# A change to a kernel

A Trainium2 kernel in raw Bass. Each change is traced through the code before it is run; then its result is given, and at the end why.

## The inputs

The reference program's inputs, by name, type and shape:

~~~text
L0_attn_x: float32 [1, 2048, 256]
L0_attn_w_qkv: float32 [768, 256]
L0_attn_w_out: float32 [256, 256]
L0_ffn_rg_w: float32 [16, 256]
L0_ffn_ru_w: float32 [16, 256]
L0_ffn_extra_scale: float32 [16]
L0_ffn_extra_bias: float32 [16]
L0_ffn_Wg: float32 [16, 176, 256]
L0_ffn_Wu: float32 [16, 176, 256]
L0_ffn_Wd: float32 [16, 256, 176]
L0_ffn_Sg: float32 [352, 256]
L0_ffn_Su: float32 [352, 256]
L0_ffn_Sd: float32 [256, 352]
L0_c: float32 [1, 256]
L0_wmod: float32 [256, 1536]
~~~

## The kernel

This version passes the check below. Parts that the changes do not touch are left out, as marked.

~~~python
from contextlib import ExitStack
import concourse.bass as bass
from concourse import mybir
P = 128
S_LEN, D = 2048, 256
HEADS, DH = 16, 16
CH = 64
KD = D // P
TILES = S_LEN // P
GROUPS = TILES // 2
NE, TOPK, FI = 16, 4, 176
FH = FI // 2
SH_I = 2 * FI
SH_K = -(-SH_I // P)
EPS = 1e-5
SCALE = 1.0 / DH ** 0.5
BIG = 2.0 ** 100
HALF = 2 * DH
VALID = 3 * HALF
MASKS = 2 * (CH - 1)
WIN = 3 * CH
CAP = S_LEN + P
STEPS = (S_LEN * TOPK + NE * (P - 1)) // P
ONE_V = 2 * DH
VC = ONE_V + 1
WIDE = 3
# ... lines 27 to 37 left out
PLACES = TOPK * S_LEN
# ... lines 39 to 46 left out
def plain(eng):
    eng.nop(nofuse=True)
# ... lines 49 to 59 left out
def runs(n, low, high=None):
    return not isinstance(n, int) or (n >= low and (high is None or n <= high))
class Chain:
    def __init__(self, eng, sem, base):
        self.eng, self.sem, self.base, self.k = eng, sem, base, 0
    def mark(self, ins):
        ins.then_inc(self.sem, 1)
        self.k += 1
        return self
    def wait(self, is_plain=False):
        self.eng.wait_ge(self.sem, self.base + self.k)
        if is_plain:
            plain(self.eng)
def three(eng, out, pairs):
    for i, (l_hi, l_lo, r_hi, r_lo) in enumerate(pairs):
        for j, (a, b) in enumerate(((l_hi, r_hi), (l_lo, r_hi), (l_hi, r_lo))):
            mm = eng.matmul(out, a, b, start=(i + j == 0), stop=(i == len(pairs) - 1 and j == 2))
    return mm
# ... lines 78 to 82 left out
        ch.mark(eng.scalar_tensor_tensor(out=a, in0=y, scalar=-0.5, in1=y, op0=ALU.mult, op1=ALU.mult)).wait()
        ch.mark(eng.tensor_tensor(b, a, v, ALU.mult)).wait()
        to = rs[:, :] if i == 2 else y
        ch.mark(eng.scalar_tensor_tensor(out=to, in0=b, scalar=1.5, in1=y, op0=ALU.add, op1=ALU.mult)).wait()
    ch.mark(eng.scalar_tensor_tensor(out=nm[:, :], in0=mv[:, :, 0], scalar=-1.0, in1=rs[:, :], op0=ALU.mult, op1=ALU.mult))
def load_queries(eng, T, g, loaded):
    for r in range(3):
        rows = T["q_scr"][g, r % 2].rearrange("m c (d h) x -> (c d) m (h x)", d=DH)
        eng.dma_start(T["QC"][r * HALF:(r + 1) * HALF].rearrange("p (m h) j x -> p m (h j x)", m=2).bitcast(F32), rows).then_inc(loaded, 16)
def load_keys(eng, T, g, par, m, loaded):
    hs = slice(m * HEADS // 2, (m + 1) * HEADS // 2)
    for r in range(3):
        rows = T["k_scr"][g, r // 2, m].rearrange("c (d h) x -> (c d) (h x)", d=DH)
        eng.dma_start(T["K2"][par][r * HALF:(r + 1) * HALF, hs, :].rearrange("p h x -> p (h x)").bitcast(F32), rows).then_inc(loaded, 16)
def send_rows(eng, T, t, par):
    for k in range(TOPK):
        eng.indirect_dma_start(T["xs_scr"], bass.IndirectOffsetOnAxis(ap=T["slot_u"][:, par, t % 2, k:k + 1], axis=0),
                               T["h2"][:, t, :], None).then_inc(T["disp"][t], 16)
def fill_up(nc, eng, A, T, low, high):
    for e in range(low, high):
        row = eng.value_load(T["pad_i"][0:1, e:e + 1])
        row = nc.s_assert_within(row, 0, NE * CAP, skip_runtime_bounds_check_because="a count of at most 2048 rows")
        eng.dma_start(T["xs_scr"][bass.ds(row, P), :], A["pads"][e * P:(e + 1) * P, :]).then_inc(T["pad_st"], 16)
def load_raw(eng, A, T, low, high, loaded):
    at = slice(low, high)
    eng.dma_start(T["raw"][:, at, 0:W_GU], A["egu"][:, at].rearrange("p e k x -> p e (k x)")).then_inc(loaded, 16)
    eng.dma_start(T["raw"][0:FH, at, W_GU:W_EXP], A["ed"][:, at].rearrange("p e k x -> p e (k x)")).then_inc(loaded, 16)
def project_qkv(nc, A, T, ctx, own):
    def sb(name, shape, dt=F32):
        return ctx.enter_context(nc.sbuf_tensor(name, shape, dt))
    def pb(name, shape):
        return ctx.enter_context(nc.psum_tensor(name, shape, F32))
    def sem(name):
        return own.enter_context(nc.semaphore(name))
    def sems(name, n):
        return [sem(f"{name}{i}") for i in range(n)]
    ident, iota_e, mod, VW, K2, MM = [T[x] for x in ("ident", "iota_e", "mod", "VW", "K2", "MM")]
# ... lines 120 to 129 left out
    c_tmp = sb("c_tmp", [P, 4, KD])
    c_col = sb("c_col", [P, KD, P])
    wmod = lent(KD, 6 * D)
    ones_f = sb("ones_f", [P, P])
    gate_a = sb("gate_a", [P, D])
    g_tmp = sb("g_tmp", [P, 3, D])
    w_raw = lent(KD, 4 * D)
    w_hl = sb("w_hl", [P, KD, 2, 3 * D], F32R)
    r_raw = sb("r_raw", [P, KD, 2 * NE])
    mk_raw = sb("mk_raw", [MASKS + 1, 2, P])
    tri_raw = sb("tri_raw", [P, 2, P])
    x_in = lent(2, 2, D)
    ln_st = sb("ln_st", [P, 2, 6])
    ln_mv = sb("ln_mv", [P, 2, 2])
    ln_nw = sb("ln_nw", [P, 4, 2])
    ln_rs = sb("ln_rs", [P, 2])
    ln_nm = sb("ln_nm", [P, 2])
    xn = lent(2, D)
# ... lines 148 to 155 stand in the diff
    c_ld, wm_ld, w_ld, k_ld, e_ld = sem("c_ld"), sems("wm_ld", 2), sem("w_ld"), sem("k_ld"), sem("e_ld")
# ... lines 157 to 168 stand in the diff
        body(0, 0, 0)
        with eng.Fori(0, GROUPS // 2 - 2) as i:
            body(2 * i + 1, 1, i)
            body(2 * i + 2, 0, i + 1)
        for g in range(GROUPS - 3, GROUPS):
            body(g, g % 2, g // 2)
    @block.sync
    def _(eng):
        eng.dma_start(c_in[:, :], A["c"]).then_inc(c_ld, 16)
        def load_in(tiles, par):
            for j, n in enumerate(tiles):
                for c in range(2):
                    src = x_t[n, c] if not isinstance(n, int) or n >= 0 else (A["x"][0:CH, :], x_t[TILES - 1, 0])[c]
                    eng.dma_start(x_in[c * CH:(c + 1) * CH, par, j, :], src).then_inc(xin_ld[par], 16)
        load_in((-1, -1), 1)
        eng.dma_start(wmod[:, :, 0:2 * D], A["wmod"][:, :, 0:2 * D]).then_inc(wm_ld[0], 16)
        load_in((0, 1), 0)
        eng.dma_start(ident[:, :], A["ident"]).then_inc(k_ld, 16)
        eng.dma_start(tri_raw[:, :, :], A["tris"]).then_inc(k_ld, 16)
        eng.dma_start(mk_raw[:, :, :], A["masks"]).then_inc(k_ld, 16)
        eng.dma_start(iota_e[:, :, :], A["iotas"]).then_inc(k_ld, 16)
        eng.dma_start(T["half"][:, :], A["halves"]).then_inc(k_ld, 16)
        eng.dma_start(T["ids"][:, :], A["ids"]).then_inc(z_st, 16)
        eng.dma_start(T["steps_c"][:, :], A["steps"]).then_inc(z_st, 16)
        eng.wait_ge(ln1_act, 2)
        load_in((2, 3), 1)
        eng.wait_ge(ln1_act, 4)
        load_in((4, 5), 0)
        def group(g, u, i):
            if runs(g, 0, GROUPS - 4):
                eng.wait_ge(ln1_act, 2 * g + 6)
                plain(eng)
                load_in((2 * g + 6, 2 * g + 7), 1 - u)
# ... lines 202 to 216 stand in the diff
        eng.wait_ge(z_st, 32)
    @block.scalar
    def _(eng):
        for j, w in enumerate(("wq", "wk", "wv", "wo")):
            eng.dma_start(w_raw[:, :, j * D:(j + 1) * D], A[w]).then_inc(w_ld, 16)
        eng.dma_start(wmod[:, :, 2 * D:6 * D], A["wmod"][:, :, 2 * D:6 * D]).then_inc(wm_ld[1], 16)
        eng.dma_start(r_raw[:, :, 0:NE], A["rg"]).then_inc(e_ld, 16)
        eng.dma_start(r_raw[:, :, NE:2 * NE], A["ru"]).then_inc(e_ld, 16)
        eng.dma_start(esc[:, 0, :], A["escale"].partition_broadcast(P)).then_inc(e_ld, 16)
        eng.dma_start(esc[:, 1, :], A["ebias"].partition_broadcast(P)).then_inc(e_ld, 16)
        eng.wait_ge(c_ld, 16)
        eng.activation(c_tmp[:, 0, :], c_in[:, :], ACT.Exp, scale=-1.0).then_inc(c_exp, 1)
        def normalise_x(g, par):
            eng.wait_ge(ln1_dve, L1_OPS * (g + 2))
            if runs(g, 0):
                eng.wait_ge(ln1_mod, g + 1)
            for j in range(2):
                eng.activation(xn[:, j, :], x_in[:, par, j, :], ACT.Identity, bias=ln_nm[:, j:j + 1],
                               scale=ln_rs[:, j:j + 1]).then_inc(ln1_act, 1)
        def h_hi(g, par, tiles):
            eng.wait_ge(th1_mm, g + 2)
# ... lines 238 to 244 stand in the diff
        normalise_x(-1, 1)
        normalise_x(0, 0)
        eng.wait_ge(w_ld, 64)
        eng.activation(w_hl[:, :, 0, :], w_raw[:, :, 0:3 * D], ACT.Copy).then_inc(w_hi, 1)
        h_hi(-1, 1, (1,))
# ... lines 250 to 269 stand in the diff
        for_groups(eng, group)
    @block.gpsimd
    def _(eng):
        for i in range(2):
            eng.memset(K2[i][VALID:VALID + 1, :, :].bitcast(F32), 0.0).then_inc(valid_set, 1)
        eng.wait_ge(valid_set, 2)
        eng.memset(K2[0][VALID:VALID + 1, :, 0:CH].bitcast(F32), -BIG).then_inc(valid_set, 1)
        eng.memset(T["QC"][VALID:VALID + 1, :, :, :].bitcast(F32), 1.0).then_inc(valid_set, 1)
        eng.wait_ge(valid_set, 4)
        def modulate(g):
            eng.wait_ge(ln1_act, 2 * g + 4)
            if runs(g, 0):
                eng.wait_ge(h1_ready, g + 1)
            eng.tensor_tensor(h_t[:, :, :], xn[:, :, :], mod[:, 1:2, :].broadcast_to([P, 2, D]), ALU.mult).then_inc(ln1_mod, 1)
            eng.wait_ge(ln1_mod, g + 2)
            if runs(g, 0):
                eng.wait_ge(th1_mm, g + 1)
            eng.tensor_tensor(h[:, :, :], h_t[:, :, :], mod[:, 0:1, :].broadcast_to([P, 2, D]), ALU.add).then_inc(h1_ready, 1)
# ... lines 288 to 294 stand in the diff
            last = b[:, :, 2 * CH:3 * CH]
            eng.tensor_scalar(a[:, :, 0:CH], last.bitcast(F32), 1.0, None, ALU.mult).then_inc(carry, 1)
        eng.wait_ge(mod_cp, 2)
        modulate(-1)
# ... lines 299 to 315 stand in the diff
        ch.mark(eng.reciprocal(c_tmp[:, 2, :], c_tmp[:, 1, :])).wait()
        ch.mark(eng.tensor_tensor(c_tmp[:, 3, :], c_in[:, :], c_tmp[:, 2, :], ALU.mult)).wait()
        for k in range(KD):
            eng.tensor_scalar(c_col[:, k, :], ones_f[:, :], c_tmp[:, 3, k:k + 1], None, ALU.mult).then_inc(c_col_done, 1)
        def stats(g, par, count):
            ch = Chain(eng, ln1_dve, L1_OPS * (g + 1))
            eng.wait_ge(xin_ld[par], 64 * count)
            if runs(g, 0):
                eng.wait_ge(ln1_act, 2 * g + 2)
                ch.wait()
            plain(eng)
            for j in range(2):
                ch.mark(eng.bn_stats(ln_st[:, j, :], x_in[:, par, j, :]))
            ch.wait(True)
            for j in range(2):
                ch.mark(eng.bn_aggr(ln_mv[:, j, :], ln_st[:, j, :]))
            ch.wait()
            inverse_std(eng, ch, ln_mv, ln_nw, ln_rs, ln_nm)
            assert ch.k == L1_OPS
        def h_lo(g, par, tiles):
            v = TH[par][:, :].rearrange("p (j k c q) -> p j k c q", j=2, k=KD, c=2)
            eng.wait_ge(hT_hi, 2 * g + 3)
            for j in tiles:
                eng.tensor_tensor(hT[:, par, :, 1, :, CH * (1 + j):CH * (2 + j)], v[:, j],
                                  f(hT[:, par, :, 0, :, CH * (1 + j):CH * (2 + j)]), ALU.subtract).then_inc(hT_lo, 1)
        stats(-1, 1, 1)
        stats(0, 0, 1)
        eng.wait_ge(mod_mm, 1)
        eng.tensor_scalar(mod[:, 0, :], QB[0][:, 0:D], 1.0, None, ALU.mult).then_inc(mod_cp, 1)
        eng.tensor_scalar(mod[:, 1, :], QB[0][:, D:2 * D], 1.0, None, ALU.add).then_inc(mod_cp, 1)
        eng.wait_ge(w_hi, 1)
        eng.tensor_tensor(w_hl[:, :, 1, :], w_raw[:, :, 0:3 * D], f(w_hl[:, :, 0, :]), ALU.subtract).then_inc(w_lo, 1)
        stats(1, 1, 2)
        h_lo(-1, 1, (1,))
        h_lo(0, 0, (0, 1))
        eng.wait_ge(mod_mm, 3)
        eng.tensor_scalar(mod[:, 2, :], VB[0][:, D:2 * D], 1.0, None, ALU.mult).then_inc(mod_cp, 1)
        eng.tensor_scalar(mod[:, 3, :], VB[1][:, 0:D], 1.0, None, ALU.add).then_inc(mod_cp, 1)
        for i, raw in enumerate((VB[0][:, 0:D], VB[1][:, D:2 * D])):
            ch = Chain(eng, gate_dve, 5 * i)
            if i:
                ch.wait()
            ch.mark(eng.tensor_scalar(g_tmp[:, 2, :], raw, -1.0, 0.25, ALU.mult, ALU.max))
            ch.mark(eng.tensor_scalar(g_tmp[:, 1, :], raw, 0.0, 2.0, ALU.is_ge, ALU.mult)).wait()
# ... lines 360 to 384 stand in the diff
                h_lo(g + 1, 1 - u, (0, 1))
# ... lines 386 to 392 stand in the diff
        stats(2, 0, 2)
        for_groups(eng, group)
    @block.tensor
    def _(eng):
        def modulation(b, bank):
            for k in range(KD):
                mm = eng.matmul(bank[:, :], c_col[:, k, :], wmod[:, k, 2 * D * b:2 * D * (b + 1)], start=(k == 0),
                                stop=(k == KD - 1))
            mm.then_inc(mod_mm, 1)
        def transpose_h(g, par, tiles):
            eng.wait_ge(h1_ready, g + 2)
            if runs(g, 1):
                eng.wait_ge(hT_lo, 2 * g - 1)
            for j in tiles:
                for k in range(KD):
# ... lines 408 to 413 stand in the diff
        eng.wait_ge(wm_ld[1], 16)
        modulation(1, VB[0])
        modulation(2, VB[1])
        eng.wait_ge(k_ld, 80)
        transpose_h(-1, 1, (1,))
        transpose_h(0, 0, (0, 1))
        eng.wait_ge(w_lo, 1)
        eng.wait_ge(mod_cp, 2)
        def group(g, u, i):
            eng.wait_ge(hT_lo, 2 * g + 3)
            eng.wait_ge(carry, g + 1)
            for j in range(4):
                if runs(g, 1):
                    eng.wait_ge(qk_lo, 4 * g + j - 3)
                cols = slice((j // 2) * D + (j % 2) * P, (j // 2) * D + (j % 2) * P + P)
                if j < 2:
                    dst = QB[j][:, 0:2 * P].rearrange("p (c x) -> p c x", c=2)
                    src = [[hT[:, u, k, hl, :, CH:WIN] for hl in range(2)] for k in range(KD)]
                else:
                    dst = QB[j][:, 0:2 * WIN]
                    src = [[hT[:, u, k, hl, :, :] for hl in range(2)] for k in range(KD)]
# ... lines 435 to 452 stand in the diff
        return ctx.enter_context(nc.sbuf_tensor(name, shape, dt))
    def pb(name, shape):
        return ctx.enter_context(nc.psum_tensor(name, shape, F32))
    def sem(name):
        return own.enter_context(nc.semaphore(name))
    def sems(name, n):
        return [sem(f"{name}{i}") for i in range(n)]
    ident, iota_e, mod, VW, QC, K2, MM = [T[x] for x in ("ident", "iota_e", "mod", "VW", "QC", "K2", "MM")]
    mask_key, mask_qry, tri, r_hl, esc, wo_hl = [T[x] for x in ("mask_key", "mask_qry", "tri", "r_hl", "esc", "wo_hl")]
    half = T["half"]
    Q2 = [sb(f"Q2_{i}", [VALID + 1, HEADS, 2, CH], F32R) for i in range(4)]
    x_res = sb("x_res", [P, 4, D])
    x1 = T["x1"]
    ln_st = sb("ln2_st", [P, 2, 6])
    ln_mv = sb("ln2_mv", [P, 2, 2])
    ln_nw = sb("ln2_nw", [P, 4, 2])
    ln_rs = sb("ln2_rs", [P, 2])
    ln_nm = sb("ln2_nm", [P, 2])
    neg_m = sb("neg_m", [P, 2, HEADS])
    mT = sb("mT", [HEADS, 2, P], F32R)
# ... lines 473 to 497 left out
    X, Y = pb("X", [P, 512]), pb("Y", [P, 512])
    SB = [pb(f"SB{i}", [P, 512]) for i in range(2)]
    TB = [pb(f"TB{i}", [P, 512]) for i in range(2)]
    O = pb("O", [P, 2, 512])
    first, xres_ld = sem("first"), sems("xres_ld", 4)
    q_ld, keys_ld, q_spread, kv_zero = sem("q_ld"), sems("keys_ld", 2), sem("q_spread"), sem("kv_zero")
    s_mm, s_red, mt_mm, mt_cp = sem("s_mm"), sem("s_red"), sem("mt_mm"), sem("mt_cp")
    mm_ld = sems("mm_ld", 2)
    st_mm, exp_done, pv_mm, nrm = sem("st_mm"), sem("exp_done"), sem("pv_mm"), sem("nrm")
    to_mm, oT_hi, oT_lo, out_mm, res_done = sem("to_mm"), sem("oT_hi"), sem("oT_lo"), sem("out_mm"), sem("res_done")
    ln2_dve, ln2_act, ln2_mod, h2_ready = [sem(x) for x in ("ln2_dve", "ln2_act", "ln2_mod", "h2_ready")]
    th2_mm, h2T_hi, h2T_lo = sem("th2_mm"), sem("h2T_hi"), sem("h2T_lo")
    x1_st, h2_st = sems("x1_st", 4), sems("h2_st", 2)
    r_mm, r_act, r_dve, r_pool, rank_mm, p_dve = [sem(x) for x in ("r_mm", "r_act", "r_dve", "r_pool", "rank_mm", "p_dve")]
    cnt_mm, cnt_cp, tb, col_mm, step_tab = [sem(x) for x in ("cnt_mm", "cnt_cp", "tb", "col_mm", "step_tab")]
# ... lines 513 to 516 left out
    def _(eng):
# ... lines 518 to 521 left out
        def load_res(n, t):
            if runs(n, 4):
                eng.wait_ge(res_done, n - 3)
                plain(eng)
            for c in range(2):
                eng.dma_start(x_res[c * CH:(c + 1) * CH, t, :], x_t[n, c]).then_inc(xres_ld[t], 16)
        def put_max(n, p2):
            eng.wait_ge(mt_cp, n + 1)
            plain(eng)
            if runs(n, 2):
                eng.wait_ge(st_mm, 4 * n - 4)
            eng.dma_start(MM[p2][MASKS:MASKS + 1, :].bitcast(F32).rearrange("o (h x) -> o h x", h=HEADS),
                          mT[:, p2, :].bitcast(F32)).then_inc(mm_ld[p2], 16)
        def keep_x1(n, t):
            eng.wait_ge(res_done, n + 1)
            plain(eng)
            for c in range(2):
                r = c * (S_LEN // 2) + n * CH
                eng.dma_start(T["x1_scr"][r:r + CH, :], x1[c * CH:(c + 1) * CH, t, :]).then_inc(x1_st[t], 16)
        def keep_h2(p, u):
            eng.wait_ge(h2_ready, p + 1)
            plain(eng)
            for c in range(2):
                r = c * (S_LEN // 2) + p * P
                eng.dma_start(T["h2_scr"][r:r + P, :].rearrange("(a q) d -> q a d", a=2),
                              h2[c * CH:(c + 1) * CH, 2 * u:2 * u + 2, 0:D]).then_inc(h2_st[u], 16)
        def queries_in(g):
            eng.wait_ge(q_spread, 4 * g)
            if not isinstance(g, int):
                plain(eng)
            load_queries(eng, T, g, q_ld)
        def keys_in(g, par, m):
            eng.wait_ge(st_mm, 8 * g - 10 if m == 0 else 8 * g - 8)
            plain(eng)
            load_keys(eng, T, g, par, m, keys_ld[m])
        queries_in(1)
        put_max(0, 0)
        def tile(n, t, e, i):
# ... lines 560 to 572 left out
            if isinstance(n, int) and n < 4:
# ... lines 574 to 587 left out
    def _(eng):
        def max_out(n, e, p2):
# ... lines 590 to 592 left out
            eng.activation(mT[:, p2, :], Y[0:HEADS, 0:P], ACT.Copy).then_inc(mt_cp, 1)
        def o_hi(m):
            eng.wait_ge(to_mm, m + 1)
            eng.activation(oT[:, 0, :, :], Y[:, 0:D].rearrange("p (k x) -> p k x", k=KD), ACT.Copy).then_inc(oT_hi, 1)
# ... lines 597 to 603 left out
        def h2_hi(p):
            eng.wait_ge(th2_mm, p + 1)
            eng.activation(h2T[:, 0], X[:, :].rearrange("p (a k x) -> p a k x", a=2, k=KD), ACT.Copy).then_inc(h2T_hi, 1)
# ... lines 607 to 614 left out
        def spread(n, t, c, count):
# ... lines 616 to 619 left out
            eng.activation(Q2[t][:, :, c, :], QC[:, :, t % 2, :], ACT.Copy, scale=half[0:VALID + 1, c:c + 1]).then_inc(q_spread, 1)
# ... lines 621 to 667 left out
    def _(eng):
        eng.nop(nofuse=True).then_inc(r_pool, RP_OPS)
# ... lines 670 to 672 left out
        def modulate(p, u, sent):
# ... lines 674 to 676 left out
            eng.tensor_tensor(h2t[:, :, :], xn2[:, :, :], mod[:, 3:4, :].broadcast_to([P, 2, D]), ALU.mult).then_inc(ln2_mod, 1)
# ... lines 678 to 682 left out
            eng.tensor_tensor(h2[:, 2 * u:2 * u + 2, 0:D], h2t[:, :, :], mod[:, 2:3, :].broadcast_to([P, 2, D]), ALU.add).then_inc(h2_ready, 1)
        def weights(g, n, par):
# ... lines 685 to 687 left out
            c.mark(eng.tensor_tensor(rw[:, 0], rt[:, 7, :, :], esc[:, 0:1, :].broadcast_to([P, 2, NE]), ALU.mult)).wait(True)
# ... lines 689 to 692 left out
            c.mark(eng.tensor_tensor(pl[:, 2], pl[:, 0], T["ids"][:, bass.ds(n, 2)].unsqueeze(2).broadcast_to([P, 2, NE]), ALU.add)).wait()
# ... lines 694 to 697 left out
        def dispatch(g, t, par):
            eng.wait_ge(r_pool, RP_OPS * g + 2 * RP_OPS)
            eng.wait_ge(p_dve, P_OPS * g + P_OPS)
            plain(eng)
            send_rows(eng, T, t, par)
        def tile(n, t, e, i):
            if isinstance(n, int) and n == 2:
                eng.wait_ge(st_mm, 8)
                eng.memset(K2[0][VALID:VALID + 1, :, 0:CH].bitcast(F32), 0.0).then_inc(kv_zero, 1)
# ... lines 707 to 712 left out
            elif n >= 6:
# ... lines 714 to 725 left out
    def _(eng):
# ... lines 727 to 734 left out
        def normalise(m):
# ... lines 736 to 738 left out
            v = O[:, :, 0:8 * VC].rearrange("p b (h x) -> p b h x", x=VC)
            eng.reciprocal(rden[:, :, :], v[:, :, :, ONE_V]).then_inc(nrm, 1)
            eng.wait_ge(nrm, 3 * m + 1)
            for c in range(2):
                r = slice(c * CH, (c + 1) * CH)
                eng.tensor_tensor(o_n[r, :].rearrange("p (b h d) -> p b h d", b=2, h=8), v[r, :, :, c * DH:(c + 1) * DH],
                                  rden[r, :, :].unsqueeze(3).broadcast_to([CH, 2, 8, DH]), ALU.mult).then_inc(nrm, 1)
# ... lines 746 to 756 left out
        def moments(m, tm, p):
# ... lines 758 to 762 left out
            plain(eng)
# ... lines 764 to 776 left out
        def b3(ap):
            return ap.unsqueeze(2).broadcast_to([P, 2, NE])
# ... lines 779 to 791 left out
        def route_probs(g):
# ... lines 793 to 798 left out
            c.mark(eng.tensor_tensor(rt[:, 8, :, :], rt[:, 7, :, :], esc[:, 1:2, :].broadcast_to([P, 2, NE]), ALU.add))
            assert c.k == 4
        def route_choice(g, par):
# ... lines 802 to 810 left out
            c.mark(eng.tensor_tensor(onehot[:, par], pk[:, par, :, 0:TOPK].unsqueeze(3).broadcast_to([P, 2, TOPK, NE]),
                                     iota_e[:, 0:1, :].unsqueeze(1).broadcast_to([P, 2, TOPK, NE]), ALU.is_equal)).wait()
# ... lines 813 to 818 left out
        def take_ranks(g):
# ... lines 820 to 823 left out
            eng.tensor_tensor(rank_f[:, :, :], v, iota_e[:, 1:2, :].broadcast_to([P, 2, NE]), ALU.add).then_inc(p_dve, 1)
        def place(g):
# ... lines 826 to 828 left out
            c.mark(eng.tensor_tensor(ohs[:, :, :, :], onehot[:, par], rank_f[:, :, :].unsqueeze(2).broadcast_to([P, 2, TOPK, NE]),
# ... lines 830 to 836 left out
        def steps_table():
# ... lines 838 to 841 left out
            def over(ap, outer):
                return (ap.unsqueeze(2) if outer else ap.unsqueeze(1)).broadcast_to([P, NE, NE])
# ... lines 844 to 868 left out
        eng.memset(msum[:, 0, 0, :].bitcast(F32), 0.0).then_inc(first, 1)
# ... lines 870 to 925 left out
    def _(eng):
        def keys(par, head, j):
            return K2[par][:, head, CH * j:CH * (j + 2)]
        def queries(t, head):
            return Q2[t][:, head].rearrange("p c x -> p (c x)")
        def scores(n, t, q):
# ... lines 932 to 934 left out
            bank = SB[q % 2]
            eng.matmul(bank[:, :].rearrange("p (h x) -> p h x", h=4), mask_qry[:, :],
                       mask_key[0:MASKS, :].unsqueeze(1).broadcast_to([MASKS, 4, P]), start=True, stop=True)
            for hh in range(4):
                mm = eng.matmul(bank[:, hh * P:(hh + 1) * P], queries(t, 4 * q + hh), keys(par, 4 * q + hh, j),
                                start=False, stop=True, skip_group_check=True)
            mm.then_inc(s_mm, 1)
        def scores_t(n, t, q):
# ... lines 943 to 945 left out
            bank = TB[q % 2]
            eng.matmul(bank[:, :], mask_key[:, :], MM[p2][:, 4 * P * q:4 * P * (q + 1)], start=True, stop=True)
            for hh in range(4):
                mm = eng.matmul(bank[:, hh * P:(hh + 1) * P], keys(par, 4 * q + hh, j), queries(t, 4 * q + hh),
                                start=False, stop=True, skip_group_check=True)
            mm.then_inc(st_mm, 1)
        def weigh(n, q):
            eng.wait_ge(exp_done, 4 * n + q + 1)
            for hh in range(4):
                head = 4 * q + hh
                at = (head % 8) * VC
                mm = eng.matmul(O[:, head // 8, at:at + WIDE * VC], prob[:, q, hh * P:(hh + 1) * P],
                                VW[:, bass.ds(HEADS * n + head, WIDE), :].rearrange("p h x -> p (h x)"), start=True, stop=True)
            mm.then_inc(pv_mm, 1)
        def transpose_max(n, p2):
            eng.wait_ge(s_red, 4 * n + 4)
            eng.transpose(Y[0:HEADS, 0:P], neg_m[:, p2, :], ident[:, :]).then_inc(mt_mm, 1)
        def transpose_o(m):
            eng.wait_ge(nrm, 3 * m + 3)
            for k in range(KD):
                mm = eng.transpose(Y[:, k * P:(k + 1) * P], o_n[:, k * P:(k + 1) * P], ident[:, :])
            mm.then_inc(to_mm, 1)
        def project_out(m):
            eng.wait_ge(oT_lo, m + 1)
            three(eng, Y[:, 0:D], [(oT[:, 0, k, :], oT[:, 1, k, :], wo_hl[:, k, 0, :], wo_hl[:, k, 1, :])
                                   for k in range(KD)]).then_inc(out_mm, 1)
        def transpose_h2(p, u):
            eng.wait_ge(h2_ready, p + 1)
            for a in range(2):
                for k in range(KD):
                    o = (2 * a + k) * P
                    mm = eng.transpose(X[:, o:o + P], h2[:, 2 * u + a, k * P:(k + 1) * P], ident[:, :])
            mm.then_inc(th2_mm, 1)
        def router(g):
            eng.wait_ge(h2T_lo, g + 1)
            for a in range(2):
                mm = three(eng, X[:, a * 2 * NE:(a + 1) * 2 * NE],
                           [(h2T[:, 0, a, k, :], h2T[:, 1, a, k, :], r_hl[:, k, 0, :], r_hl[:, k, 1, :]) for k in range(KD)])
            mm.then_inc(r_mm, 1)
        def ranks(g, par):
            eng.wait_ge(r_dve, R_OPS * g + R_OPS)
            for a in range(2):
                eng.matmul(X[:, a * NE:(a + 1) * NE], tri[:, 0, :], mask_e[:, par, a, :], start=True, stop=False)
                mm = eng.matmul(X[:, a * NE:(a + 1) * NE], tri[:, 1, :], msum[:, par, a, :], start=False, stop=True)
            mm.then_inc(rank_mm, 1)
        eng.nop(nofuse=True).then_inc(rank_mm, 1)
# ... lines 992 to 998 left out
        def tile(n, t, e, i):
# ... lines 1000 to 1036 left out
            if runs(n, 0, TILES - 3):
# ... lines 1038 to 1040 left out
                if isinstance(n, int) and n == 2:
# ... lines 1042 to 1062 left out
        for a in range(2):
            mm = eng.matmul(X[0:1, a * P:(a + 1) * P], entry_c[:, a:a + 1], ident[:, :], start=True, stop=True)
        mm.then_inc(col_mm, 1)
def experts_and_output(nc, A, T, out, ctx, own):
    def sb(name, shape, dt=F32):
        return ctx.enter_context(nc.sbuf_tensor(name, shape, dt))
    def pb(name, shape):
        return ctx.enter_context(nc.psum_tensor(name, shape, F32))
    def sem(name):
        return own.enter_context(nc.semaphore(name))
    def sems(name, n):
        return [sem(f"{name}{i}") for i in range(n)]
# ... lines 1075 to 1096 left out
    XT = [pb(f"XT{i}", [P, 512]) for i in range(2)]
    GU = [pb(f"GU{i}", [P, 512]) for i in range(2)]
    HT = [pb(f"HT{i}", [P, 512]) for i in range(2)]
    YP = [pb(f"YP{i}", [P, 512]) for i in range(2)]
    sgu_ld, sdn_ld, w_last = sem("sgu_ld"), sem("sdn_ld"), sem("w_last")
    w_rest, pad_st = T["w_rest"], T["pad_st"]
    sh_hi, sh_lo, sdn_gb, h_zero = sem("sh_hi"), sem("sh_lo"), sem("sdn_gb"), sem("h_zero")
    w_hi2, gu_lo, dn_lo, dn_lo_v = sem("w_hi2"), sem("gu_lo"), sem("dn_lo"), sem("dn_lo_v")
    xs_ld = sems("xs_ld", 4)
    xt_mm, xT_hi2, xT_lo2 = sem("xt_mm"), sem("xT_hi2"), sem("xT_lo2")
    gu_mm, silu, gated = sem("gu_mm"), sem("silu"), sem("gated")
    ht_mm, aT_hi, aT_lo = sem("ht_mm"), sem("aT_hi"), sem("aT_lo")
    y_mm, y_out, picked = sem("y_mm"), sem("y_out"), sem("picked")
    sent = sems("sent", 2)
    four_ld, add_ld, fold, z_fold = sems("four_ld", TILES // 2), sems("add_ld", 4), sem("fold"), sem("z_fold")
    z_late, final, o_out = sem("z_late"), sem("final"), sem("o_out")
# ... lines 1113 to 1115 left out
    def step_entry(eng, a, s, most):
        value = eng.value_load(step_i[0:1, a, bass.ds(s, 1)])
        return nc.s_assert_within(value, 0, most, skip_runtime_bounds_check_because="the table's entries are bounded where it is made")
    def gu_of(tensor, e, k):
        return tensor[:, bass.ds(e, 1), k * 2 * FI:(k + 1) * 2 * FI].rearrange("p o x -> p (o x)")
    def dn_of(tensor, e, k):
        at = W_GU if tensor is lo else 0
        return tensor[0:FH, bass.ds(e, 1), at + k * D:at + (k + 1) * D].rearrange("p o x -> p (o x)")
# ... lines 1124 to 1127 left out
    def load_add(eng, q):
        at = slice(4 * q, 4 * q + 4)
        eng.dma_start(to_add[:, at, :], T["x1_scr"].rearrange("(p n) d -> p n d", p=P)[:, at, :]).then_inc(add_ld[q], 16)
    def load_planes(eng, g):
        at = slice(2 * g, 2 * g + 2)
        eng.dma_start(planes[:, at], ys[0:PLACES, :].rearrange("(p n k) d -> p n k d", p=P, k=TOPK)[:, at]).then_inc(four_ld[g], 16)
    @block.sync
    def _(eng):
# ... lines 1136 to 1140 left out
        def load_x(s, t):
            if runs(s, 4):
                eng.wait_ge(xt_mm, s - 3)
                plain(eng)
                eng.wait_ge(picked, s - 3)
                plain(eng)
            row = step_entry(eng, 0, s, NE * CAP + 3 * P)
            eng.dma_start(x_st[:, t, :], xs[bass.ds(row, P), :]).then_inc(xs_ld[t], 16)
# ... lines 1149 to 1157 left out
        def step(s, r, i, first, last):
# ... lines 1159 to 1163 left out
        def store_out(g):
            at = slice(2 * g, 2 * g + 2)
# ... lines 1166 to 1170 left out
        for k, g in enumerate(LOADED):
# ... lines 1172 to 1175 left out
    def _(eng):
        def x_hi(w, p2):
# ... lines 1178 to 1180 left out
            eng.activation(xT[:, p2, 0, :, :], XT[p2][:, 0:D].rearrange("p (k x) -> p k x", k=KD), ACT.Copy).then_inc(xT_hi2, 1)
        def gate(w, p2, bank, width):
# ... lines 1183 to 1185 left out
            eng.activation(g_act[:, p2, 0:width], bank[:, 0:width], ACT.Silu).then_inc(silu, 1)
        def a_hi(w, p2, rows, k):
# ... lines 1188 to 1190 left out
            eng.activation(aT[0:rows, p2, 0, 0:k, :], HT[p2][0:rows, 0:k * P].rearrange("p (k x) -> p k x", k=k),
                           ACT.Copy).then_inc(aT_hi, 1)
        def split_hi(e):
            eng.activation(gu_hi[:, e, :], raw[:, e, 0:W_GU], ACT.Copy).then_inc(w_hi2, 1)
            eng.activation(dn_hi[:, e, :], raw[0:FH, e, W_GU:W_EXP], ACT.Copy).then_inc(w_hi2, 1)
        for e in range(AHEAD):
# ... lines 1197 to 1201 left out
            if e == 4:
                eng.wait_ge(sgu_ld, 16)
                eng.activation(sgu_hl[:, :, 0, :, :], sgu_raw[:, :, :, :], ACT.Copy).then_inc(sh_hi, 1)
            if e == 6:
                eng.wait_ge(sdn_gb, 1)
                eng.activation(sdn_hl[:, :, 0, :], sdn_raw[:, :, :], ACT.Copy).then_inc(sh_hi, 1)
        x_hi(0, 0)
        x_hi(1, 1)
        def pick(s, r):
            entry = step_entry(eng, 1, s, NE - 1)
            eng.activation(coef[:, r:r + 1], x_st[:, r % 4, bass.ds(D + entry, 1)], ACT.Copy)
            eng.activation(ids_st[:, r:r + 1], x_st[:, r % 4, bass.ds(IDS + entry, 1)].bitcast(I32), ACT.Copy).then_inc(picked, 1)
        for s in range(2):
            pick(s, s)
        def step(s, r, i, first, last):
# ... lines 1217 to 1219 left out
            if isinstance(s, int) and s == 1:
# ... lines 1221 to 1225 left out
            if isinstance(s, int) and AHEAD + s < NE:
# ... lines 1227 to 1240 left out
    def _(eng):
        for t in (2, 3):
            send_rows(eng, T, t, (GROUPS - 1) % 2)
        for p in range(2):
            for k in range(2):
                first = PLACES + NE * P + (2 * p + k) * P
                eng.dma_start(ys[first:first + P, :], A["pads"][0:P, 0:D]).then_inc(sent[p], 16)
# ... lines 1248 to 1255 left out
        def step(s, r, i, first, last):
            q = r // 2 % 2
            if r % 2 == 0 and runs(s, 4):
                eng.wait_ge(sent[q], 32 * i + 32)
                plain(eng)
            eng.wait_ge(y_out, s + 1)
            plain(eng)
            eng.indirect_dma_start(ys, bass.IndirectOffsetOnAxis(ap=ids_st[:, r:r + 1].bitcast(U32), axis=0), results(r % 8),
# ... lines 1264 to 1268 left out
        for n, g in enumerate(LOADED):
# ... lines 1270 to 1285 left out
    def _(eng):
# ... lines 1287 to 1290 left out
        def a_lo(w, p2, rows, k):
            eng.wait_ge(aT_hi, w + 1)
            eng.tensor_tensor(aT[0:rows, p2, 1, 0:k, :], HT[p2][0:rows, 0:k * P].rearrange("p (k x) -> p k x", k=k),
                              aT[0:rows, p2, 0, 0:k, :].bitcast(F32), ALU.subtract).then_inc(aT_lo, 1)
# ... lines 1295 to 1315 left out
        def add_kept(k, g):
            at = slice(2 * g, 2 * g + 2)
# ... lines 1318 to 1327 left out
        for e in range(AHEAD):
# ... lines 1329 to 1333 left out
            if e == 4:
                eng.wait_ge(sdn_ld, 16)
                eng.tensor_tensor(sdn_raw[:, :, :], sdn_raw[:, :, :],
                                  gb[:, :].unsqueeze(1).broadcast_to([P, SH_K, D]), ALU.mult).then_inc(sdn_gb, 1)
# ... lines 1338 to 1349 left out
        def step(s, r, i, first, last):
# ... lines 1351 to 1357 left out
            if isinstance(s, int) and AHEAD + s < NE:
                gu_low(AHEAD + s)
        for_steps(eng, step, NS)
        for n in range(TILES):
# ... lines 1362 to 1368 left out
            elif n < KEPT + 2:
# ... lines 1370 to 1382 left out
    def _(eng):
        def transpose_x(w, t, count):
            eng.wait_ge(xs_ld[t], 16 * count)
            for k in range(KD):
                mm = eng.transpose(XT[t % 2][:, k * P:(k + 1) * P], x_st[:, t, k * P:(k + 1) * P], ident[:, :])
            mm.then_inc(xt_mm, 1)
        def x_pairs(p2, k):
            return xT[:, p2, 0, k, :], xT[:, p2, 1, k, :]
        def transpose_a(w, p2, rows, blocks):
            eng.wait_ge(gated, w + 1)
            for k in range(blocks):
                mm = eng.transpose(HT[p2][0:rows, k * P:(k + 1) * P], h_act[:, p2, k * rows:(k + 1) * rows], ident[:, :])
            mm.then_inc(ht_mm, 1)
        def shared_gate_up(w, p2):
# ... lines 1397 to 1399 left out
            for u in range(2):
                mm = three(eng, GU[u][:, 0:SH_I], [x_pairs(p2, k) + (sgu_hl[:, k, 0, u, :], sgu_hl[:, k, 1, u, :]) for k in range(KD)])
            mm.then_inc(gu_mm, 1)
        def shared_down(w, p2):
            eng.wait_ge(aT_lo, w + 1)
            three(eng, YP[p2][:, 0:D], [(aT[:, p2, 0, k, :], aT[:, p2, 1, k, :], sdn_hl[:, k, 0, :], sdn_hl[:, k, 1, :])
                                        for k in range(SH_K)]).then_inc(y_mm, 1)
        def gate_up(w, p2, e):
            eng.wait_ge(xT_lo2, w + 1)
            three(eng, GU[p2][:, 0:2 * FI],
                  [x_pairs(p2, k) + (gu_of(gu_hi, e, k), gu_of(lo, e, k)) for k in range(KD)]).then_inc(gu_mm, 1)
        def down(w, p2, e):
            eng.wait_ge(aT_lo, w + 1)
            three(eng, YP[p2][:, 0:D],
# ... lines 1414 to 1420 left out
        def step(s, r, i, first, last):
            w, p2, t = s, r % 2, r % 4
            if isinstance(s, int) and s == 0:
                eng.wait_ge(sh_lo, 1)
            if isinstance(s, int) and s < 3:
                eng.wait_ge(gu_lo, s + 1)
                eng.wait_ge(dn_lo_v, s + 1)
            if isinstance(s, int) and s == 3:
# ... lines 1429 to 1431 left out
            if first:
# ... lines 1433 to 1461 left out
def program(nc, A, out):
    with ExitStack() as keep:
        T = {}
        for name, shape in (("q_scr", (GROUPS, 2, 2, 2, P, P)), ("k_scr", (GROUPS, 2, 2, 2, P, WIN)),
# ... lines 1466 to 1479 left out
        at_v, at_x1 = FIRST * W_EXP, FIRST * W_EXP + (TILES * HEADS + WIDE - 1) * VC
        T["raw"], T["lent"] = raw, flat[:, 0:at_v]
        T["VW"] = flat[:, at_v:at_x1].rearrange("p (h x) -> p h x", x=VC)
        T["x1"] = flat[:, at_x1:at_x1 + 4 * D].rearrange("p (t d) -> p t d", t=4)
        with ExitStack() as shared:
            for name, shape, dt in (("mod", [P, 4, D], F32), ("esc", [P, 2, NE], F32),
                                    ("mask_key", [MASKS + 1, P], F32R), ("mask_qry", [MASKS, P], F32R),
                                    ("tri", [P, 2, P], F32R), ("r_hl", [P, KD, 2, 2 * NE], F32R),
                                    ("wo_hl", [P, KD, 2, D], F32R), ("half", [P, 2], F32),
                                    ("QC", [VALID + 1, HEADS, 2, CH], F32R)):
                T[name] = shared.enter_context(nc.sbuf_tensor(name, shape, dt))
            for name, shape in (("K2", [VALID + 1, HEADS, WIN]),
                                ("MM", [MASKS + 1, HEADS * P])):
# ... lines 1493 to 1503 left out
def constants():
    import numpy as np
    q, r = np.arange(CH), np.arange(CH - 1)
    masks = np.zeros((MASKS + 1, 2, P), np.float32)
    masks[r, 0, r] = 1
    masks[CH - 1 + r, 0, CH + 1 + r] = 1
    masks[MASKS, 0, :] = 1
    hidden = np.concatenate([q[None, :] > r[:, None], q[None, :] <= r[:, None]], 0)
    masks[:MASKS, 1, :] = np.where(np.concatenate([hidden, hidden], 1), -BIG, 0.0)
    tris = np.zeros((P, 2, P), np.float32)
    tris[:, 0, :] = np.triu(np.ones((P, P)), 1)
    tris[:, 1, :] = 1
    halves = (np.arange(P)[:, None] // DH % 2 == np.arange(2)[None, :]).astype(np.float32)
    e = np.arange(NE, dtype=np.float32)
    iotas = np.broadcast_to(np.stack([e, e * CAP]), (P, 2, NE))
    w = np.arange(P)[:, None]
    steps = np.concatenate([w, NE * CAP + P * (w % 4), np.tile(P * e, (P, 1))], 1)
    def rows(first, n):
        r = np.zeros((n, HW), np.float32)
        r[:, IDS:HW] = np.arange(first, first + n, dtype=np.uint32).view(np.float32)[:, None]
        return r
    p = np.arange(P)
    ids = (p // CH * (S_LEN // 2) + p % CH)[:, None] + CH * np.arange(TILES)[None, :]
    return {"pads": rows(PLACES, NE * P), "spare": rows(PLACES + NE * P, 4 * P), "ids": (TOPK * ids).astype(np.float32),
            "steps": steps.astype(np.float32), "ident": np.eye(P, dtype=np.float32), "masks": masks, "tris": tris, "halves": halves,
            "iotas": np.ascontiguousarray(iotas, dtype=np.float32)}
def host_layout(x):
# ... lines 1531 to 1534 left out
    def by_dim(w):
        return np.asarray(w).reshape(2, HEADS // 2, DH, D).transpose(0, 2, 1, 3).reshape(D, D)
# ... lines 1537 to 1546 left out
    return a | constants()
# ... lines 1548 to 1559 left out
~~~

## The check

Each version is built for the chip and then run in the instruction-level simulator with its race detector on. The run must end, and the outputs must be finite and agree with the reference within bounds. A version can fail by a data race, a semaphore race, a deadlock, NaN or inf, wrong values, a read of memory that it has not written, or a refusal by the build. The simulator fills memory that was never written with NaN and refuses most reads of bytes that still belong to an earlier tile. The race detector takes semaphore waits and drains, with what follows from them, as order. Queue order serves between TensorE's matmuls and transposes, except in the row-tile case below; on another engine it does not order a compute instruction's write after an earlier compute instruction's read, whatever the distance. It also counts as data races, when nothing orders them, two engines on one PSUM bank and 32-partition quadrant, reads included; two matmuls from different row tiles of one tiling mode into one bank and quadrant; and two Pool instructions in which different Q7 cores both read or both write the same 16 partitions, the cores being counted from each operand's start partition. A wait on an engine's compute instruction covers its earlier compute instructions. Most reads of SBUF or PSUM bytes last written under another tensor's name are refused, padding included.

## Change 1, to the kernel above

~~~diff
--- before.py
+++ after.py
@@ -148,8 +148,8 @@
     h_t = lent(2, D)
     h = lent(2, D)
     hT = sb("hT", [P, 2, KD, 2, 2, WIN], F32R)
-    q_ev = sb("q_ev", [P, 2, 2, 2 * P], F32R)
-    k_ev = sb("k_ev", [P, 2, 2, 2 * WIN], F32R)
+    q_ev = [sb(f"q_ev{i}", [P, 2, 2, 2 * P], F32R) for i in range(2)]
+    k_ev = [sb(f"k_ev{i}", [P, 2, 2, 2 * WIN], F32R) for i in range(2)]
     TH = [pb(f"TH{i}", [P, 512]) for i in range(2)]
     QB = [pb(f"QB{i}", [P, 512]) for i in range(4)]
     VB = [pb(f"VB{i}", [P, 512]) for i in range(2)]
@@ -157,12 +157,12 @@
     c_exp, c_dve, c_col_done = sem("c_exp"), sem("c_dve"), sem("c_col_done")
     mod_mm, mod_cp, gate_dve = sem("mod_mm"), sem("mod_cp"), sem("gate_dve")
     w_hi, w_lo, wo_dve, wo_hi, wo_lo, cst = [sem(x) for x in ("w_hi", "w_lo", "wo_dve", "wo_hi", "wo_lo", "cst")]
-    valid_set, z_st = sem("valid_set"), sem("z_st")
+    valid_set, z_st, mm_set = sem("valid_set"), sem("z_st"), sem("mm_set")
     xin_ld = sems("xin_ld", 2)
     ln1_dve, ln1_act, ln1_mod, h1_ready = [sem(x) for x in ("ln1_dve", "ln1_act", "ln1_mod", "h1_ready")]
     th1_mm, hT_hi, hT_lo, carry = sem("th1_mm"), sem("hT_hi"), sem("hT_lo"), sem("carry")
     qk_mm, qk_hi, qk_lo, qk_st, qk0_ld = [sem(x) for x in ("qk_mm", "qk_hi", "qk_lo", "qk_st", "qk0_ld")]
-    v_mm, v_ev = sem("v_mm"), sem("v_ev")
+    v_mm, v_ev, v_moved = sem("v_mm"), sem("v_ev"), sem("v_moved")
     block = ctx.enter_context(nc.Block())
     x_t = A["x"].rearrange("(c n q) d -> n c q d", c=2, n=TILES)
     def for_groups(eng, body):
@@ -202,15 +202,9 @@
             eng.wait_ge(qk_lo, 4 * g + 4)
             plain(eng)
             eng.dma_start(q_scr[g].rearrange("l m c p x -> p (l m c) x"),
-                          q_ev[:, :, :, :].rearrange("p l m (c x) -> p (l m c) x", c=2).bitcast(F32)).then_inc(qk_st, 16)
+                          q_ev[u][:, :, :, :].rearrange("p l m (c x) -> p (l m c) x", c=2).bitcast(F32)).then_inc(qk_st, 16)
             eng.dma_start(k_scr[g].rearrange("l m c p x -> p (l m c) x"),
-                          k_ev[:, :, :, :].rearrange("p l m (c x) -> p (l m c) x", c=2).bitcast(F32)).then_inc(qk_st, 16)
-            if isinstance(g, int) and g in (GROUPS - 3, GROUPS - 2):
-                eng.wait_ge(qk_st, 32 * g)
-                if g == GROUPS - 3:
-                    load_queries(eng, T, 0, qk0_ld)
-                for m in range(2):
-                    load_keys(eng, T, g - (GROUPS - 3), g - (GROUPS - 3), m, qk0_ld)
+                          k_ev[u][:, :, :, :].rearrange("p l m (c x) -> p (l m c) x", c=2).bitcast(F32)).then_inc(qk_st, 16)
         for_groups(eng, group)
         eng.wait_ge(qk_st, 32 * GROUPS)
         eng.wait_ge(qk0_ld, 5 * LD)
@@ -238,7 +232,7 @@
             if runs(g, 1):
                 eng.wait_ge(carry, g)
             if runs(g, 2):
-                eng.wait_ge(v_mm, 2 * g - 2)
+                eng.wait_ge(v_mm, g)
             v = TH[par][:, :].rearrange("p (j k c q) -> p j k c q", j=2, k=KD, c=2)
             for j in tiles:
                 eng.activation(hT[:, par, :, 0, :, CH * (1 + j):CH * (2 + j)], v[:, j], ACT.Copy).then_inc(hT_hi, 1)
@@ -250,20 +244,22 @@
         h_hi(0, 0, (0, 1))
         normalise_x(1, 1)
         def group(g, u, i):
-            for j, ev in enumerate((q_ev, q_ev, k_ev, k_ev)):
-                if j == 0 and runs(g, 1):
-                    eng.wait_ge(qk_st, 32 * g)
+            for j, ev in enumerate((q_ev[u], q_ev[u], k_ev[u], k_ev[u])):
+                if j == 0 and runs(g, 2):
+                    eng.wait_ge(qk_st, 32 * g - 32)
+                    plain(eng)
                 eng.wait_ge(qk_mm, 4 * g + j + 1)
                 eng.activation(ev[:, 0, j % 2, :], QB[j][:, 0:ev.shape[3]], ACT.Copy).then_inc(qk_hi, 1)
             if runs(g, 0, GROUPS - 3):
                 normalise_x(g + 2, u)
             if runs(g, 0, GROUPS - 2):
                 h_hi(g + 1, 1 - u, (0, 1))
-            for j in range(2):
-                eng.wait_ge(v_mm, 2 * g + j + 1)
+            first = isinstance(g, int) and g == 0
+            for n, bank in ((0, 1), (1, 0)) if first else ((2 * g + 1, u),):
+                eng.wait_ge(v_mm, n + 1 if first else g + 2)
                 plain(eng)
-                eng.activation(VW[:, bass.ds(HEADS * (2 * g + j), HEADS), 0:2 * DH].rearrange("p h (w d) -> p w h d", w=2),
-                               VB[j][:, :].rearrange("p (w h d) -> p w h d", w=2, h=HEADS), ACT.Copy).then_inc(v_ev, 1)
+                eng.activation(VW[:, bass.ds(HEADS * n, HEADS), 0:2 * DH].rearrange("p h (w d) -> p w h d", w=2),
+                               VB[bank][:, :].rearrange("p (w h d) -> p w h d", w=2, h=HEADS), ACT.Copy).then_inc(v_ev, 1)
             if isinstance(g, int) and g == GROUPS - 3:
                 eng.wait_ge(wo_dve, KD)
                 eng.activation(wo_hl[:, :, 0, :], w_raw[:, :, 3 * D:4 * D], ACT.Copy).then_inc(wo_hi, 1)
@@ -288,7 +284,7 @@
         def carry_on(g, par):
             eng.wait_ge(hT_lo, 2 * g + 1)
             if runs(g, 2):
-                eng.wait_ge(v_mm, 2 * g - 2)
+                eng.wait_ge(v_mm, g)
             plain(eng)
             a = hT[:, par].rearrange("p k l c x -> p (k l c) x")
             b = hT[:, 1 - par].rearrange("p k l c x -> p (k l c) x")
@@ -299,17 +295,42 @@
         modulate(0)
         carry_on(0, 0)
         modulate(1)
+        def move_values(g):
+            def window(n, low):
+                return VW[low:low + CH, bass.ds(HEADS * n, HEADS), :].rearrange("p h x -> p (h x)")
+            eng.wait_ge(v_ev, g + 2)
+            plain(eng)
+            if runs(g, 1):
+                eng.dma_start(window(2 * g, CH), window(2 * g + 1, 0)).then_inc(v_moved, 16)
+            if runs(g, 0, GROUPS - 2):
+                eng.dma_start(window(2 * g + 2, 0), window(2 * g + 1, CH)).then_inc(v_moved, 16)
         def group(g, u, i):
             if runs(g, 0, GROUPS - 2):
                 carry_on(g + 1, 1 - u)
             if runs(g, 0, GROUPS - 3):
                 modulate(g + 2)
+            if runs(g, 1):
+                move_values(g - 1)
+        eng.wait_ge(cst, 2)
         for_groups(eng, group)
+        eng.wait_ge(qk_st, 64)
+        load_queries(eng, T, 0, qk0_ld)
+        for p in range(2):
+            for m in range(2):
+                load_keys(eng, T, p, p, m, qk0_ld)
+        eng.wait_ge(k_ld, 80)
+        for i in range(2):
+            eng.tensor_copy(MM[i][0:MASKS, :].rearrange("p (h x) -> p h x", h=HEADS),
+                            mk_raw[0:MASKS, 1:2, :].broadcast_to([MASKS, HEADS, P])).then_inc(mm_set, 1)
+        move_values(GROUPS - 1)
+        eng.wait_ge(v_moved, 16 * 2 * (GROUPS - 1))
     @block.vector
     def _(eng):
         def f(ap):
             return ap.bitcast(F32)
         eng.memset(ones_f[:, :], 1.0).then_inc(c_dve, 1)
+        eng.memset(VW[:, 0:TILES * HEADS, ONE_V:VC], 1.0).then_inc(cst, 1)
+        eng.memset(VW[:, TILES * HEADS:, :], 0.0).then_inc(cst, 1)
         ch = Chain(eng, c_dve, 1)
         eng.wait_ge(c_exp, 1)
         ch.mark(eng.tensor_scalar(c_tmp[:, 1, :], c_tmp[:, 0, :], 1.0, None, ALU.add)).wait()
@@ -360,25 +381,21 @@
             ch.mark(eng.tensor_tensor(g_tmp[:, 0, :], raw, g_tmp[:, 2, :], ALU.max)).wait()
             eng.scalar_tensor_tensor(out=(gate_a[:, :], T["gb"][:, :])[i], in0=g_tmp[:, 1, :], scalar=-1.0,
                                      in1=g_tmp[:, 0, :], op0=ALU.add, op1=ALU.mult).then_inc(gate_dve, 2)
-        def constants_and_out_weights():
+        def out_weights():
             eng.wait_ge(gate_dve, 5)
             for k in range(KD):
                 eng.tensor_tensor(w_raw[:, k, 3 * D:4 * D], w_raw[:, k, 3 * D:4 * D], gate_a[:, :], ALU.mult).then_inc(wo_dve, 1)
+        def constants():
             eng.wait_ge(k_ld, 80)
             eng.tensor_copy(mask_key[:, :], mk_raw[:, 0, :]).then_inc(cst, 1)
             eng.tensor_copy(mask_qry[:, :], mk_raw[0:MASKS, 1, :]).then_inc(cst, 1)
             eng.tensor_copy(tri[:, :, :], tri_raw[:, :, :]).then_inc(cst, 1)
-            for i in range(2):
-                eng.tensor_copy(MM[i][0:MASKS, :].rearrange("p (h x) -> p h x", h=HEADS),
-                                mk_raw[0:MASKS, 1:2, :].broadcast_to([MASKS, HEADS, P])).then_inc(cst, 1)
-            eng.memset(VW[:, 0:TILES * HEADS, ONE_V:VC], 1.0).then_inc(cst, 1)
-            eng.memset(VW[:, TILES * HEADS:, :], 0.0).then_inc(cst, 1)
             eng.wait_ge(e_ld, 64)
             eng.tensor_copy(r_hl[:, :, 0, :], r_raw[:, :, :]).then_inc(cst, 1)
-            eng.wait_ge(cst, 8)
+            eng.wait_ge(cst, 6)
             eng.tensor_tensor(r_hl[:, :, 1, :], r_raw[:, :, :], f(r_hl[:, :, 0, :]), ALU.subtract).then_inc(cst, 1)
         def group(g, u, i):
-            for j, ev in enumerate((q_ev, q_ev, k_ev, k_ev)):
+            for j, ev in enumerate((q_ev[u], q_ev[u], k_ev[u], k_ev[u])):
                 eng.wait_ge(qk_hi, 4 * g + j + 1)
                 eng.tensor_tensor(ev[:, 1, j % 2, :], QB[j][:, 0:ev.shape[3]], f(ev[:, 0, j % 2, :]), ALU.subtract).then_inc(qk_lo, 1)
             if runs(g, 0, GROUPS - 2):
@@ -386,7 +403,9 @@
             if runs(g, 0, GROUPS - 4):
                 stats(g + 3, 1 - u, i + 3)
             if isinstance(g, int) and g == 0:
-                constants_and_out_weights()
+                out_weights()
+            if isinstance(g, int) and g == GROUPS - 3:
+                constants()
             if isinstance(g, int) and g == GROUPS - 1:
                 eng.wait_ge(wo_hi, 1)
                 eng.tensor_tensor(wo_hl[:, :, 1, :], w_raw[:, :, 3 * D:4 * D], f(wo_hl[:, :, 0, :]), ALU.subtract).then_inc(wo_lo, 1)
@@ -408,6 +427,12 @@
                     o = (2 * j + k) * P
                     mm = eng.transpose(TH[par][:, o:o + P], h[:, j, k * P:(k + 1) * P], ident[:, :])
             mm.then_inc(th1_mm, 1)
+        def values(bank, u, rows):
+            for c in range(2):
+                mm = three(eng, bank[:, c * D:(c + 1) * D],
+                           [(hT[:, u, k, 0, c, rows], hT[:, u, k, 1, c, rows], w_hl[:, k, 0, 2 * D:3 * D], w_hl[:, k, 1, 2 * D:3 * D])
+                            for k in range(KD)])
+            mm.then_inc(v_mm, 1)
         eng.wait_ge(c_col_done, 2)
         eng.wait_ge(wm_ld[0], 16)
         modulation(0, QB[0])
@@ -435,18 +460,14 @@
                 three(eng, dst, [(w_hl[:, k, 0, cols], w_hl[:, k, 1, cols], *src[k]) for k in range(KD)]).then_inc(qk_mm, 1)
             if runs(g, 0, GROUPS - 2):
                 transpose_h(g + 1, 1 - u, (0, 1))
-            for j in range(2):
-                if runs(g, 1):
-                    eng.wait_ge(v_ev, 2 * g + j - 1)
-                elif j == 0:
-                    eng.wait_ge(mod_cp, 4)
-                    eng.wait_ge(gate_dve, 10)
-                win = slice(CH * j, CH * (j + 2))
-                for c in range(2):
-                    mm = three(eng, VB[j][:, c * D:(c + 1) * D],
-                               [(hT[:, u, k, 0, c, win], hT[:, u, k, 1, c, win], w_hl[:, k, 0, 2 * D:3 * D], w_hl[:, k, 1, 2 * D:3 * D])
-                                for k in range(KD)])
-                mm.then_inc(v_mm, 1)
+            if isinstance(g, int) and g == 0:
+                eng.wait_ge(mod_cp, 4)
+                eng.wait_ge(gate_dve, 10)
+            else:
+                eng.wait_ge(v_ev, g)
+            if isinstance(g, int) and g == 0:
+                values(VB[1], u, slice(0, 2 * CH))
+            values(VB[u], u, slice(CH, WIN))
         for_groups(eng, group)
 def attention_and_routing(nc, A, T, ctx, own):
     def sb(name, shape, dt=F32):
~~~

### Trace

1. Hunks in order.
 - `q_ev`/`k_ev` become lists of two buffers.
 - New semaphores `mm_set` and `v_moved`.
 - Sync stores from `q_ev[u]`, `k_ev[u]`. Its early query/key loads, with their `qk_st` wait, are removed.
 - `h_hi` waits `v_mm` at g instead of 2g-2.
 - Scalar's evacuation wait becomes `qk_st >= 32g-32` from g = 2. V evacuation is two windows at g = 0, then one.
 - `carry_on` has the same `v_mm` renumbering.
 - Pool gains `move_values` (SBUF to SBUF DMAs inside VW), the query/key loads, and the MM copies.
 - Vector does the VW memsets first, splits the constants function, and waits `cst` at 6.
 - TensorE computes window 0 in `VB[1]` and window 1 in `VB[0]`, then window 2g+1 in `VB[u]`.

2. V counting. In group 0, `values(VB[1], ...)` makes `v_mm` 1 and `values(VB[u], ...)` makes it 2. Group g then makes it g+2. Scalar takes (0, bank 1) at 1, (1, bank 0) at 2, then `v_mm >= g+2` on `VB[u]`. `v_ev` is g+2 after group g. TensorE at g = 1 waits `v_ev >= 1`, which is window 0 leaving `VB[1]`. At g = 2 it waits for 2, which is window 1 leaving `VB[0]`. At g = 7 it waits for 7, which is group 5 leaving `VB[1]`. Each bank is free before reuse, and only Scalar increments `v_ev`.

3. hT reuse. `h_hi(g)` and `carry_on(g)` overwrite the buffer last read by group g-2, whose matmuls end at `v_mm` = g. For g = 2 that is 2, both of group 0's windows. Matmuls complete in program order, so the QK reads before them are covered too. The new number is exact.

4. Do the moves carry the right rows? Window 2g is hT columns 0:128 and window 2g+1 is columns 64:192. Rows 64:128 of window 2g equal rows 0:64 of window 2g+1. Rows 0:64 of window 2g+2 are the carried columns, rows 64:128 of window 2g+1. Both copies agree with that. Column `ONE_V` is also copied, and is written by the memsets at `cst` 1 and 2. Pool waits `cst, 2` before any move, and Vector makes all the increments in order. Scalar writes columns 0:32 only, disjoint from the memset of column 32. The sources are ready at `v_ev >= g+2`.

5. How many moves are issued? GROUPS is 8. `body(0)` skips the move, since `runs(0, 1)` is false. The Fori has i = 0, 1, so groups 1 to 4, and calls `move_values(g - 1)` with a symbolic argument. `runs` returns true for every non-int. So group 1's trip, logically `move_values(0)`, also issues `window(0, CH) <- window(1, 0)`. The values match what window 0 already holds, and `v_ev >= 2` orders it after Scalar's write, so the data stays right. The count does not: the loop gives 4 × 2 = 8, groups 5, 6, 7 give 6, and `move_values(7)` gives 1. That is 15 DMAs, 240 increments. The closing line is `eng.wait_ge(v_moved, 16 * 2 * (GROUPS - 1))`, which is 224. So it can pass with one DMA's worth of increments outstanding, and not necessarily the last issued DMA's. The VW reads of the next stage lose their order if nothing unseen supplies it.

6. The doubled evacuation buffers. Scalar: `if j == 0 and runs(g, 2): eng.wait_ge(qk_st, 32 * g - 32)`. The intent is that group g-2's two stores have finished reading `q_ev[u]`, `k_ev[u]`. Trip g = 2: the wait is for 32, meaning group 0's stores. Sync issues group 1's stores after `qk_lo >= 8`, which needs Scalar's group 1, and Scalar's group 1 has no `qk_st` wait. Sync itself has no `qk_st` wait between groups. So group 0's and group 1's stores, four DMAs each adding 16 to one semaphore, can be in flight together.

7. Could something force group 0's stores to complete before group 1's add anything? Candidates are the waits in Sync's group: `ln1_act` for the input load and `qk_lo`. Neither depends on a store. Both groups are issued on the same SP queue. The Trainium skill's DMA page says completion there is not FIFO per issuing engine, and that two in-flight DMAs sharing one semaphore can meet a wait with the later one's early engine completions. So 32 may be reached with, say, part of group 0's `k_ev` store missing and part of group 1's stores counted. Scalar then overwrites `q_ev[0]` while a store may still read it.

8. Middle and last trips. At g = 4 the wait is for 96, while group 3's stores may bring the total to 128. At g = 7 it is for 192, with a possible 224. In the version before, the wait was 32g before group g's evacuation, when exactly 32g had been issued, so the value was reached only by all of them. The change keeps one semaphore for two slots, and the wait no longer names particular increments.

9. Pool's `eng.wait_ge(qk_st, 64)` before `load_queries(eng, T, 0, qk0_ld)` and the keys of groups 0 and 1. Up to 256 increments may be posted or in flight by then. Scalar's threshold waits of step 6 are the printed predecessors and are themselves ambiguous, so the DRAM reads of `q_scr[0]` and `k_scr[0..1]` have the same weakness. The load count is 3 + 4 × 3 = 15 DMAs; the value of LD is in lines left out.

10. Remaining places. QC and K2 loads touch rows 0:96, while Pool's memsets touch row 96. The MM copies read `mk_raw` after `k_ld >= 80`, SBUF to SBUF, legal on Pool. `cst` at 6 is two memsets, three masks and `r_hl`, six in all. `out_weights` still precedes the `wo_dve` use at group 5. The new SBUF is 4096 + 6144 bytes per partition; the total cannot be formed from the printed lines. No cycle appears: Pool at group g waits for `v_ev` g+1, from Scalar's group g-1, whose needs Pool has already served.

11. Weighing. Two semaphores carry the trouble. `qk_st` is met at group 2 by increments of either of two groups' stores; `v_moved` is short by 16 at the end. The first comes earliest and is structural in every group from 2 on. It would also show as an overwrite of `q_ev` under a store, but the ambiguous wait is what is met first. The forecast is a semaphore race on `qk_st`, with a plain data race the next likeliest report.

Verdict before the run: it fails with a semaphore race (chance of passing: 7 in 100).

### Result

The version failed with a semaphore race.

~~~text
SemaphoreRace: SP (I-136) increments semaphore 141:qk_st from 32 to 48 and is not ordered after Activation (I-332)'s wait for it >= 32, which can be met by SP (I-87) (incremented it to 16), SP (I-88) (incremented it to 32) and also by SP (I-88) (incremented it to 32) and this update: on hardware the wait may pass after either.
~~~

## Trying a fix

Step 6 found it: I-87 and I-88 are group 0's stores, I-136 a store of group 1, I-332 Scalar's wait at g = 2. Each buffer needs its own `qk_st`; Pool's and Sync's waits follow. Step 5's short `v_moved` total, 224 of 240, is mended too.

~~~diff
--- before.py
+++ after.py
@@ -162,5 +162,6 @@
     ln1_dve, ln1_act, ln1_mod, h1_ready = [sem(x) for x in ("ln1_dve", "ln1_act", "ln1_mod", "h1_ready")]
     th1_mm, hT_hi, hT_lo, carry = sem("th1_mm"), sem("hT_hi"), sem("hT_lo"), sem("carry")
-    qk_mm, qk_hi, qk_lo, qk_st, qk0_ld = [sem(x) for x in ("qk_mm", "qk_hi", "qk_lo", "qk_st", "qk0_ld")]
+    qk_mm, qk_hi, qk_lo, qk0_ld = [sem(x) for x in ("qk_mm", "qk_hi", "qk_lo", "qk0_ld")]
+    qk_st = sems("qk_st", 2)
     v_mm, v_ev, v_moved = sem("v_mm"), sem("v_ev"), sem("v_moved")
     block = ctx.enter_context(nc.Block())
@@ -203,9 +204,10 @@
             plain(eng)
             eng.dma_start(q_scr[g].rearrange("l m c p x -> p (l m c) x"),
-                          q_ev[u][:, :, :, :].rearrange("p l m (c x) -> p (l m c) x", c=2).bitcast(F32)).then_inc(qk_st, 16)
+                          q_ev[u][:, :, :, :].rearrange("p l m (c x) -> p (l m c) x", c=2).bitcast(F32)).then_inc(qk_st[u], 16)
             eng.dma_start(k_scr[g].rearrange("l m c p x -> p (l m c) x"),
-                          k_ev[u][:, :, :, :].rearrange("p l m (c x) -> p (l m c) x", c=2).bitcast(F32)).then_inc(qk_st, 16)
+                          k_ev[u][:, :, :, :].rearrange("p l m (c x) -> p (l m c) x", c=2).bitcast(F32)).then_inc(qk_st[u], 16)
         for_groups(eng, group)
-        eng.wait_ge(qk_st, 32 * GROUPS)
+        for p in range(2):
+            eng.wait_ge(qk_st[p], 16 * GROUPS)
         eng.wait_ge(qk0_ld, 5 * LD)
         eng.wait_ge(z_st, 32)
@@ -247,5 +249,5 @@
             for j, ev in enumerate((q_ev[u], q_ev[u], k_ev[u], k_ev[u])):
                 if j == 0 and runs(g, 2):
-                    eng.wait_ge(qk_st, 32 * g - 32)
+                    eng.wait_ge(qk_st[u], 32 * i)
                     plain(eng)
                 eng.wait_ge(qk_mm, 4 * g + j + 1)
@@ -314,5 +316,6 @@
         eng.wait_ge(cst, 2)
         for_groups(eng, group)
-        eng.wait_ge(qk_st, 64)
+        for p in range(2):
+            eng.wait_ge(qk_st[p], 32)
         load_queries(eng, T, 0, qk0_ld)
         for p in range(2):
@@ -324,5 +327,5 @@
                             mk_raw[0:MASKS, 1:2, :].broadcast_to([MASKS, HEADS, P])).then_inc(mm_set, 1)
         move_values(GROUPS - 1)
-        eng.wait_ge(v_moved, 16 * 2 * (GROUPS - 1))
+        eng.wait_ge(v_moved, 16 * (2 * GROUPS - 1))
     @block.vector
     def _(eng):
~~~

At group 2i + u exactly i earlier groups have stored from buffer u, so 32i names all their increments, and the next store of that parity follows Scalar's wait. Pool's waits for 32 are safe: later increments follow the counted ones. Sync expects 128 on each semaphore, Pool 240 moves' increments. The risk is one more semaphore, and a fault in the moves or in the left-out lines that the first report hid. Chance of passing: 80 in 100.

The patched version passed the check.

The run confirms that the patched version passes. It cures the fault: each buffer's threshold now names its own stores, and the double buffering and moves stay. "Each buffer needs its own `qk_st`" is too strong: a Sync wait between groups would also do, giving up overlap between their stores. Neither Pool's old wait for 64 nor `v_moved` at 224 was run alone. The patched version was not run on a chip.

## Why change 1 failed

The rule behind the message is that a threshold must be met by one set of increments, unless any other increment is ordered after the wait or after the increments that it counts. Before the change, Scalar's `32 * g` asked for everything issued by then. A chip can be harmed: by the Trainium skill's DMA page the wait may pass early, and Scalar could then overwrite `q_ev[0]` or `k_ev[0]` under a store.

The trace in hindsight. Steps 6 and 7 decided it, with the right cause. Step 6 is false in "Scalar's group 1 has no `qk_st` wait": in the `Fori` g is symbolic, `runs(g, 2)` is true, and the wait is for 0, which holds nothing back. The result settles that group 1's store can count towards 32; it does not settle Pool's wait for 64 in step 9. Step 5's second fault recounts correctly: 8 + 6 + 1 = 15 moves, 240 against 224. The patched version waits for 240; whether the shortfall alone would fail was not run. Step 9 left the value of LD open, since it stands in left-out lines.

To carry over. When a wait is relaxed, as when a DMA staging buffer is doubled, check each increment of its semaphore that the lower threshold is not meant to count. If one is ordered neither after the wait nor after the increments that are meant, the threshold no longer names the DMAs whose end it stands for.
